# A change to a kernel

A Trainium2 kernel in raw Bass. Each change is traced through the code before it is run; then its result is given, and at the end why.

## The inputs

From the reference program:

~~~python
kernel_name = 'mk_adj_ffn_d2_adj_r2_2837a0'
~~~

The reference program's inputs, by name, type and shape:

~~~text
x: float32 [128, 128, 128]
adj: int32 [128, 128]
L0_gnn_W: float32 [128, 128]
L0_gnn_a: float32 [256, 1]
L0_ffn_Wg: float32 [128, 8]
L0_ffn_bg: float32 [8]
L0_ffn_bias: float32 [8]
L0_ffn_W1: float32 [8, 128, 256]
L0_ffn_b1: float32 [8, 256]
L0_ffn_W2: float32 [8, 256, 128]
L0_ffn_b2: float32 [8, 128]
L1_gnn_W: float32 [4, 128, 32]
L1_gnn_a: float32 [4, 64]
L1_ffn_gate_w: float32 [128, 8]
L1_ffn_gate_b: float32 [8]
L1_ffn_W1: float32 [8, 128, 256]
L1_ffn_b1: float32 [8, 256]
L1_ffn_W2: float32 [8, 256, 128]
L1_ffn_b2: float32 [8, 128]
~~~

## The kernel

This version passes the check below. Parts that the changes do not touch are left out, as marked.

~~~python
from contextlib import ExitStack
import concourse.bass as bass
from concourse import mybir
F32 = mybir.dt.float32
BF16 = mybir.dt.bfloat16
I32 = mybir.dt.int32
U32 = mybir.dt.uint32
ALU = mybir.AluOpType
ACT = mybir.ActivationFunctionType
AX_X = mybir.AxisListType.X
P = 128
QG = 4
TQ = 8
RQ = 4
NE = 8
HID = 256
PAIRS = [(a, b) for a in range(NE) for b in range(a + 1, NE)]
NPAIR = len(PAIRS)
ROW = P + 5
# ... lines 20 to 22 left out
EPS = 1e-5
ALPHA = 0.2
MASKED = -9.0e15
NEVER = -3.0e38
def build_program(nc, x, adj, gnn_w, gnn_a, gate_w, gate_b, w1, b1, w2, b2, consts, out):
    NG = x.shape[0]
    NQ = NG // QG
    NB = NQ // RQ
    RG = QG * RQ
# ... lines 32 to 41 stand in the diff
        def sb(name, shape, dt=F32):
            return ctx.enter_context(nc.sbuf_tensor(name, shape, dt))
        def sem(name):
            return ctx.enter_context(nc.semaphore(name))
        X = sb("X", [P, NG, ROW])
        ident = sb("ident", [P, P])
# ... lines 48 to 53 left out
        W = [sb(f"W{l}", [P, P]) for l in range(2)]
        WT = [sb(f"WT{l}", [P, P]) for l in range(2)]
        A = [sb(f"A{l}", [P, 2, HEADS[l]]) for l in range(2)]
        wa1 = [sb(f"wa1_{l}", [P, HEADS[l], P]) for l in range(2)]
        wa2 = [sb(f"wa2_{l}", [P, HEADS[l], P]) for l in range(2)]
        Wg = [sb(f"Wg{l}", [P, NE]) for l in range(2)]
        gb_in = sb("gb_in", [P, 3, NE])
        gbias = [sb(f"gbias{l}", [P, NE]) for l in range(2)]
# ... lines 62 to 73 stand in the diff
        nmx = two("nmx", [P, 4])
        negm = [sb(f"negm{k}", [P, 4]) for k in range(4)]
        rel = two("rel", [P, 4 * P])
        es = two("es", [P, 4 * P])
        ps = two("ps", [P, 4 * P])
        pT = two("pT", [P, 4 * P])
        rowsum = [sb(f"rowsum{k}", [P, QG * max(HEADS)]) for k in range(4)]
# ... lines 81 to 83 left out
        ex = two("ex", [P, QG * P])
        xn2 = two("xn2", [P, QG, P])
        xn2T = two("xn2T", [P, QG * P])
        lg = sb("lg", [P, RG, NE])
        m1 = sb("m1", [P, RG])
        lm = sb("lm", [P, RG, NE])
        EX = sb("EX", [P, RG, NE])
# ... lines 91 to 96 stand in the diff
        code = sb("code", [P, RG])
        den = sb("den", [P, RG])
        cw = sb("cw", [P, RG, NE])
        cwh = sb("cwh", [P, RG, NE])
        pc = sb("pc", [P, (RG + 1) * NPAIR], BF16)
        slm = sb("slm", [P, RG, NPAIR])
        slotf = sb("slotf", [P, RG])
# ... lines 104 to 106 left out
        revidx, pow2, pow2x2 = (cst[:, k * NE:(k + 1) * NE] for k in range(3))
        pairconst, region, grow_region, grow_lower, grow_upper = (
# ... lines 109 to 114 left out
        wpair = sb("wpair", [P, RG, 2])
# ... lines 116 to 133 left out
        ya = two("ya", [P, P])
        yo = [sb(f"yo{k}", [P, P]) for k in range(4)]
        bank = [ctx.enter_context(nc.psum_tensor(f"bank{k}", [P, 512], F32)) for k in range(8)]
        T_, H_, E_, PT_, O_, G_ = bank[0], bank[1], bank[2:4], bank[4], bank[5:7], bank[7]
        XT_, HH_, Y_ = bank[0:2], bank[2:6], bank[6:8]
        consts_in, consts_dve, consts_pool = sem("consts_in"), sem("consts_dve"), sem("consts_pool")
# ... lines 140 to 148 stand in the diff
        pT_done, pT_copied, o_done = sem("pT_done"), sem("pT_copied"), sem("o_done")
        rinv_done, hp_done, mn_done, ex_done = sem("rinv_done"), sem("hp_done"), sem("mn_done"), sem("ex_done")
        pos_added, resid_done = sem("pos_added"), sem("resid_done")
        x2T_done, x2T_copied, logits_done, lg_done = sem("x2T_done"), sem("x2T_copied"), sem("logits_done"), sem("lg_done")
        route, lm_done, EX_done, pc_done = sem("route"), sem("lm_done"), sem("EX_done"), sem("pc_done")
        ranks_done, slots_done, scattered = sem("ranks_done"), sem("slots_done"), sem("scattered")
        plan, tvals_done, tableT_done, table_done = sem("plan"), sem("tvals_done"), sem("tableT_done"), sem("table_done")
        padded, absorbed = sem("padded"), sem("absorbed")
        staged_upper = sem("staged_upper")
        xs_in = [sem(f"xs_in{k}") for k in range(TQ)]
        xsn_done, staged, xsT_done, xsT_copied = sem("xsn_done"), sem("staged"), sem("xsT_done"), sem("xsT_copied")
        hh_done, act_done, y_done, ya_done, yo_done = sem("hh_done"), sem("act_done"), sem("y_done"), sem("ya_done"), sem("yo_done")
        y_out = [sem(f"y_out{k}") for k in range(4)]
        base_reset, placing = sem("base_reset"), sem("placing")
# ... lines 163 to 171 stand in the diff
                step(t, t % RQ, t // RQ)
        def tile_steps(eng, step, tail):
            for t in range(TQ):
                step(t, t % TQ, 0)
            with eng.Fori(1, NT // TQ) as b:
# ... lines 177 to 182 left out
        def there(t, lag, n):
            return not isinstance(t, int) or 0 <= t - lag < n
        def wait(eng, s, value):
            if not isinstance(value, int) or value > 0:
                eng.wait_ge(s, value)
# ... lines 188 to 199 left out
        def graph(q, g, lo, hi):
            if isinstance(q, int):
                return X[:, QG * q + g, lo:hi]
            return X[:, bass.ds(q * QG + g, 1), lo:hi].rearrange("p a d -> p (a d)")
# ... lines 204 to 207 left out
        def each(t, n):
            return t.unsqueeze(2).to_broadcast([P, t.shape[1], n])
        def along(t, k):
            return t.unsqueeze(1).to_broadcast([P, k, t.shape[1]])
# ... lines 212 to 216 left out
        def _(sp):
# ... lines 218 to 238 left out
            for l in range(2):
# ... lines 240 to 254 left out
                sp.wait_ge(plan, (l + 1) * PLAN_LINKS)
                sp.wait_ge(scattered, 16 * NG * (l + 1))
                zero_ends(sp, range(0, NPAIR, 2))
                sp.wait_ge(padded, 16 * (NPAIR * (l + 1) + 1))
                sp.wait_ge(table_done, l + 1)
# ... lines 260 to 270 left out
        def _(pool):
# ... lines 272 to 284 left out
            pool.memset(ident[:, :], 0.0).then_inc(consts_pool, 1)
# ... lines 286 to 289 left out
                               pattern=[[-1, P]], channel_multiplier=1)
            pool.affine_select(out=lower[:, :], in_=lower[:, :], compare_op=ALU.is_ge, fill=1.0, base=0,
                               pattern=[[-1, P]], channel_multiplier=1).then_inc(consts_pool, 1)
            def pool_held(s, value):
# ... lines 294 to 339 stand in the diff
                        pool_held(yo_done, NT * l + t + 1)
                        pool.indirect_dma_start(result, bass.IndirectOffsetOnAxis(
                            ap=xs[j][:, ROW - 1:ROW].bitcast(U32), axis=0), yo[j % 4][:, :], None,
                            bounds_check=NG * P - 1, oob_is_err=False).then_inc(y_out[j % 4], 16)
                tile_steps(pool, store_rows, 0)
        @block.tensor
        def _(pe):
            pe.wait_ge(consts_pool, 4)
            pe.wait_ge(consts_in, 16 * N_CONSTS)
            for l in range(2):
                mm = pe.transpose(bank[l][:, 0:P], W[l][:, :], ident[:, :])
            mm.then_inc(setup_pe, 1)
            pe.wait_ge(setup_act, 2)
            for l in range(2):
                for c in range(2):
                    mm = pe.matmul(bank[2 + 2 * l + c][:, 0:HEADS[l] * P], WT[l][:, :], each(A[l][:, c, :], P),
                                   start=True, stop=True)
            mm.then_inc(setup_pe, 1)
            pe.wait_ge(setup_act, 6)
            pe.wait_ge(consts_dve, 3)
            for l in range(2):
                H = HEADS[l]
                hs = P // H
# ... lines 363 to 370 stand in the diff
                    mm.then_inc(xT_done, 1)
                def project(t, j):
                    if not there(t, 1, NQ):
                        return
                    G = l * NQ + t - 1
                    wait(pe, h_copied, G)
                    pe.wait_ge(xT_copied, G + 1)
                    for g in range(QG):
                        mm = pe.matmul(H_[:, g * P:(g + 1) * P], xnT[(j - 1) % 2][:, g * P:(g + 1) * P], W[l][:, :],
                                       start=True, stop=True)
                    mm.then_inc(h_done, 1)
                def scores(t, j, u0):
                    q, ph, u, n, exists = unit(l, t, j, u0, "scores")
# ... lines 384 to 387 left out
                    wait(pe, e_done, n - 1)
                    pe.matmul(e[:, :], identb[:, :], along(maskneg[:, :], 4), start=True, stop=False)
                    if l == 0:
                        pe.matmul(e[:, :], wa2[0][:, 0, :], xT[:, :], start=False, stop=False)
                        for g in range(QG):
                            mm = pe.matmul(e[:, g * P:(g + 1) * P], xT[:, g * P:(g + 1) * P], wa1[0][:, 0, :],
                                           start=False, stop=(g == QG - 1))
                    else:
                        xg = xT[:, u * P:(u + 1) * P]
                        pe.matmul(e[:, :], xg, wa1[1][:, :, :], start=False, stop=False)
                        for h in range(H):
                            mm = pe.matmul(e[:, h * P:(h + 1) * P], wa2[1][:, h, :], xg,
                                           start=False, stop=(h == H - 1))
                    mm.then_inc(s_done, 1)
                def turn(t, j, u0):
                    q, ph, u, n, exists = unit(l, t, j, u0, "turn")
# ... lines 404 to 407 left out
                    for i in range(4):
                        mm = pe.transpose(PT_[:, i * P:(i + 1) * P], ps[k][:, i * P:(i + 1) * P], ident[:, :])
                    mm.then_inc(pT_done, 1)
                def mix(t, j, u0):
                    q, ph, u, n, exists = unit(l, t, j, u0, "mix")
                    if not exists:
                        return
                    G = l * NQ + q
                    k = ph % 2 if l == 0 else u % 2
                    if u == 0:
                        pe.wait_ge(h_copied, G + 1)
                        wait(pe, hp_done, G - 1)
                    pe.wait_ge(pT_copied, n + 1)
                    for i in range(4):
                        p_i = pT[k][:, i * P:(i + 1) * P]
                        if l == 0:
                            c = slice(i * P, (i + 1) * P)
                        else:
                            c = slice(u * P + i * hs, u * P + (i + 1) * hs)
# ... lines 427 to 456 stand in the diff
                                       start=False, stop=(s == RG))
                    mm.then_inc(ranks_done, 1)
# ... lines 459 to 471 stand in the diff
                            turn(t, j, u)
# ... lines 473 to 484 stand in the diff
                    mm = pe.transpose(T_[0:3, c * P:(c + 1) * P], tvals[:, c, :], ident[:, :])
                mm.then_inc(tableT_done, 1)
                def tile(t, j, b):
                    T = NT * l + t
                    if there(t, 0, NT):
                        pe.wait_ge(xsn_done, T + 1)
                        pe.transpose(XT_[j % 2][:, 0:P], xsn[j % 4][:, :], ident[:, :]).then_inc(xsT_done, 1)
                    if there(t, 1, NT):
# ... lines 493 to 496 left out
                        for c in range(4):
                            mm = pe.matmul(HH_[k][:, c * P:(c + 1) * P],
                                           wst[k][:, c // 2, (c % 2) * P:(c % 2 + 1) * P], xsT[k % 2][:, :],
                                           start=True, stop=True)
                        mm.then_inc(hh_done, 1)
                    if there(t, 2, NT):
                        k = (j - 2) % 4
                        wait(pe, yo_done, T - 3)
                        pe.wait_ge(act_done, T - 1)
                        for e in range(2):
# ... lines 507 to 509 left out
                            for c in range(2):
                                mm = pe.matmul(y, hh[k % 2][:, 2 * e + c, :],
                                               wst[k][:, e, SECOND + c * P:SECOND + (c + 1) * P],
                                               start=False, stop=(c == 1))
                        mm.then_inc(y_done, 1)
                tile_steps(pe, tile, 2)
        @block.scalar
        def _(act):
            act.preload_act_table_set("exp_and_others")
            act.wait_ge(setup_pe, 1)
            for l in range(2):
                act.activation(WT[l][:, :], bank[l][:, 0:P], ACT.Copy).then_inc(setup_act, 1)
            act.wait_ge(setup_pe, 2)
            for l in range(2):
                for c, wa in enumerate((wa1, wa2)):
                    act.activation(wa[l][:, :, :].rearrange("p h d -> p (h d)"),
                                   bank[2 + 2 * l + c][:, 0:HEADS[l] * P], ACT.Copy).then_inc(setup_act, 1)
            for l in range(2):
                H = HEADS[l]
                def copy_xT(t, j):
                    if there(t, 1, NQ):
                        act.wait_ge(xT_done, l * NQ + t)
                        act.activation(xnT[(j - 1) % 2][:, :], T_[:, :], ACT.Copy).then_inc(xT_copied, 1)
                def copy_h(t, j):
                    if there(t, 1, NQ):
                        act.wait_ge(h_done, l * NQ + t)
                        act.activation(hsb[(j - 1) % 4][:, :], H_[:, :], ACT.Copy).then_inc(h_copied, 1)
                def rectify(t, j, u0):
                    q, ph, u, n, exists = unit(l, t, j, u0, None)
                    if exists:
                        k = ph % 2 if l == 0 else u % 2
                        act.wait_ge(max_done, n + 1)
                        act.activation(rel[k][:, :], E_[k][:, :], ACT.Relu, scale=1.0 - ALPHA).then_inc(rel_done, 1)
                def exps(t, j, u0):
                    q, ph, u, n, exists = unit(l, t, j, u0, "exps")
                    if exists:
                        k = ph % 2 if l == 0 else u % 2
                        act.wait_ge(e_done, n + 1)
                        for i in range(4):
                            ins = act.activation(ps[k][:, i * P:(i + 1) * P], es[k][:, i * P:(i + 1) * P], ACT.Exp,
                                                 bias=negm[ph if l == 0 else u][:, i:i + 1],
                                                 accum_out=rowsum[ph][:, 4 * u + i:4 * u + i + 1])
                        ins.then_inc(p_done, 1)
                def copy_pT(t, j, u0):
                    q, ph, u, n, exists = unit(l, t, j, u0, "turn")
                    if exists:
                        k = ph % 2 if l == 0 else u % 2
                        act.wait_ge(pT_done, n + 1)
                        act.activation(pT[k][:, :], PT_[:, :], ACT.Copy).then_inc(pT_copied, 1)
                def exp_neg(t, j):
                    if there(t, 4, NQ):
# ... lines 561 to 594 stand in the diff
                            copy_pT(t, j, u)
                            if u == 0:
                                copy_x2T(t, j)
                            elif u == 1:
                                copy_xT(t, j)
                            elif u == 2:
                                exp_neg(t, j)
# ... lines 602 to 608 stand in the diff
                act.wait_ge(scattered, 16 * NG * (l + 1))
                zero_ends(act, range(1, NPAIR, 2))
                func = ACT.Gelu if l else ACT.Relu
                act.wait_ge(experts_in, 16 * 3 * NE * (l + 1))
                act.wait_ge(packed, (l + 1) * PACK_LINKS)
                act.wait_ge(table_done, l + 1)
                def tile(t, j, b):
                    T = NT * l + t
                    if there(t, 0, NT):
                        col = slice(t, t + 1) if isinstance(t, int) else bass.ds(t, 1)
                        expert = act.value_load(table[2:3, col], min_val=0, max_val=NE - 1)
                        act.activation(wst[j % 4][:, 1, :], experts[:, bass.ds(expert, 1), :].rearrange(
                            "p a c -> p (a c)"), ACT.Copy).then_inc(staged_upper, 1)
                        act.wait_ge(xsT_done, T + 1)
                        act.activation(xsT[j % 2][:, :], XT_[j % 2][:, 0:P], ACT.Copy).then_inc(xsT_copied, 1)
                    if there(t, 1, NT):
                        k = (j - 1) % 4
                        act.wait_ge(hh_done, T)
                        for c in range(4):
                            ins = act.activation(hh[k % 2][:, c, :], HH_[k][:, c * P:(c + 1) * P], func,
                                                 bias=wst[k][:, c // 2, HID + c % 2:HID + c % 2 + 1])
                        ins.then_inc(act_done, 1)
# ... lines 631 to 634 left out
        def _(dve):
            def linker(s, before, links):
                done = [0]
                def run(ins):
                    done[0] += 1
                    assert done[0] <= links
                    ins.then_inc(s, 1)
                    dve.wait_ge(s, before + done[0])
                return run
            def held(s, value):
                dve.wait_ge(s, value)
                dve.sem_inc(absorbed, 1)
            dve.wait_ge(consts_in, 16 * N_CONSTS)
            dve.tensor_scalar(maskneg[:, :], adj_i[:, :], 0, MASKED, ALU.is_le, ALU.mult).then_inc(consts_dve, 1)
            dve.tensor_tensor(gbias[0][:, :], gb_in[:, 0, :], gb_in[:, 1, :], ALU.add).then_inc(consts_dve, 1)
            dve.tensor_copy(gbias[1][:, :], gb_in[:, 2, :]).then_inc(consts_dve, 1)
# ... lines 651 to 665 stand in the diff
                    if not exists:
                        return
                    k = ph % 2 if l == 0 else u % 2
                    dve.wait_ge(s_done, n + 1)
                    dve.tensor_reduce(nmx[k][:, :], E_[k][:, :].rearrange("p (b c) -> p b c", b=4), AX_X, ALU.max,
# ... lines 671 to 674 left out
                def leaky(t, j, u0):
                    q, ph, u, n, exists = unit(l, t, j, u0, "leaky")
# ... lines 677 to 680 left out
                    dve.scalar_tensor_tensor(es[k][:, :], E_[k][:, :], ALPHA, rel[k][:, :], ALU.mult,
                                             ALU.add).then_inc(e_done, 1)
                def weigh(t, j):
                    if not there(t, 4, NQ):
                        return
                    G = l * NQ + t - 4
                    k = j % 2
                    dve.wait_ge(o_done, t - 3 if l == 0 else NQ + (t - 3) * QG)
                    dve.reciprocal(rinv[:, 0:QG * H], rowsum[j][:, 0:QG * H]).then_inc(rinv_done, 1)
                    dve.wait_ge(rinv_done, G + 1)
                    dve.tensor_tensor(hp[k][:, :].rearrange("p (b c) -> p b c", b=QG * H),
                                      O_[j % 2][:, :].rearrange("p (b c) -> p b c", b=QG * H),
                                      each(rinv[:, 0:QG * H], P // H), ALU.mult).then_inc(hp_done, 1)
                    dve.wait_ge(hp_done, G + 1)
                    dve.tensor_scalar(mn[k][:, :], hp[k][:, :], 0.0, None, ALU.min).then_inc(mn_done, 1)
                def residual(t, j):
# ... lines 697 to 699 left out
                    G = l * NQ + q
                    k = j % 2
                    h3 = hp[k][:, :].rearrange("p (g d) -> p g d", g=QG)
                    dve.scalar_tensor_tensor(h3, h3, 0.0, xcols(q, 0, P), ALU.max, ALU.add).then_inc(pos_added, 1)
                    dve.wait_ge(pos_added, G + 1)
# ... lines 705 to 768 stand in the diff
                    ranks = G_[:, 0:RG * NPAIR].rearrange("p (g c) -> p g c", g=RG)
                    link(dve.tensor_tensor(slm[:, :, :], ranks, along(base[:, :], RG), ALU.add))
                    link(dve.tensor_tensor(slm[:, :, :], slm[:, :, :],
                                           pc[:, 0:RG * NPAIR].rearrange("p (g c) -> p g c", g=RG), ALU.mult))
                    link(dve.tensor_reduce(slotf[:, :], slm[:, :, :], AX_X, ALU.add))
                    dve.tensor_scalar(of_batch(idx_rows[l], b), slotf[:, :], 1.0, None, ALU.mult)
                    dve.tensor_tensor(base[:, :], base[:, :], G_[:, RG * NPAIR:(RG + 1) * NPAIR],
                                      ALU.add).then_inc(slots_done, 1)
                def step(t, j, B):
# ... lines 778 to 787 stand in the diff
                        for u in range(4):
# ... lines 789 to 798 stand in the diff
                            else:
                                choose(t, j, B)
                link = linker(packed, l * PACK_LINKS, PACK_LINKS)
                dve.wait_ge(b2_in, 16 * (l + 1))
# ... lines 803 to 807 left out
                link(dve.scalar_tensor_tensor(b2_rows[:, :], b2_part[:, 1, :], ident[0:3, 1:2], b2_rows[:, :],
                                            ALU.mult, ALU.add))
                link(dve.scalar_tensor_tensor(experts[0:3, :, LAST:PACK].bitcast(BF16),
                                            b2_part[:, 2, :].rearrange("p (e d) -> p e d", e=NE), ident[0:3, 2:3],
                                            b2_rows[:, :].rearrange("p (e d) -> p e d", e=NE), ALU.mult, ALU.add))
                if l:
# ... lines 814 to 820 stand in the diff
                link(V.tensor_copy(base_i[:, :], base[:, :]))
                link(V.tensor_tensor(cnt[:, :], base[:, :], region, ALU.subtract))
                link(V.tensor_scalar(cnt_i[:, :], cnt[:, :], float(P - 1), None, ALU.add))
                link(V.tensor_scalar(cnt_j[:, :], cnt_i[:, :], P.bit_length() - 1, None, ALU.arith_shift_right))
                link(V.tensor_copy(ntile[:, :], cnt_j[:, :]))
                link(V.tensor_tensor_scan(cum[:, :], ones_pair[:, :], ntile[:, :], 0.0, ALU.mult, ALU.add))
# ... lines 827 to 837 left out
                V.scalar_tensor_tensor(tvals[:, :, 0], tstart[:, :], float(P), tvals[:, :, 0], ALU.mult,
                                       ALU.add).then_inc(tvals_done, 1)
                V.wait_ge(tableT_done, l + 1)
                V.tensor_copy(table[:, :], T_[0:3, 0:TB]).then_inc(table_done, 1)
                V.wait_ge(experts_in, 16 * 3 * NE * (l + 1))
                V.wait_ge(table_done, l + 1)
                def tile(t, j, b):
                    T = NT * l + t
                    if there(t, 0, NT):
# ... lines 847 to 849 left out
                        dve.tensor_scalar(xsn[j % 4][:, :], xs[j][:, 0:P], xs[j][:, P:P + 1], xs[j][:, P + 1:P + 2],
                                          ALU.subtract, ALU.mult).then_inc(xsn_done, 1)
                        dve.tensor_copy(wst[j % 4][:, 0, :], experts[:, bass.ds(expert, 1), :].rearrange(
                            "p a c -> p (a c)")).then_inc(staged, 1)
                    if there(t, 3, NT):
                        k = (j - 3) % 4
                        row = xs[(j - 3) % TQ]
                        wait(dve, y_out[k], (b * 2 + ((j - 3) // 4 + in_slot(k, 4) * l)) * 16)
                        dve.wait_ge(y_done, T - 2)
                        dve.scalar_tensor_tensor(ya[k % 2][:, :], Y_[k % 2][:, 0:P], row[:, P + 2:P + 3],
                                                 row[:, 0:P], ALU.mult, ALU.add).then_inc(ya_done, 1)
# ... lines 861 to 864 left out
def shape_constants(np, n_graphs):
    cap = n_graphs * P + P
    e = np.arange(NE)
    lo, hi = np.array(PAIRS).T
# ... lines 869 to 895 left out
~~~

## The check

Each version is built for the chip and then run in the instruction-level simulator with its race detector on. The run must end, and the outputs must be finite and agree with the reference within bounds. A version can fail by a data race, a semaphore race, a deadlock, NaN or inf, wrong values, a read of memory that it has not written, or a refusal by the build. The simulator fills memory that was never written with NaN and refuses most reads of bytes that still belong to an earlier tile.

## Change 1, to the kernel above

~~~diff
--- before.py
+++ after.py
@@ -32,10 +32,11 @@
     NT = NG + NPAIR - 1
     CAP = NG * P + P
     HEADS = (1, gnn_w[1].shape[0])
+    MOMENTS = NQ + 5
     N_CONSTS = 7 + len(gate_b) + 2 * HEADS[1]
-    ROUTE_LINKS, PLACE_LINKS, PLAN_LINKS, PACK_LINKS = 23, 3, 21, 8
+    ROUTE_LINKS, PLACE_LINKS, PLAN_LINKS, PACK_LINKS = 24, 3, 21, 8
     TB = 2 * P
-    assert NT <= TB and NB >= 3 and P % HEADS[1] == 0
+    assert NT <= TB and NB >= 4 and P % HEADS[1] == 0
     rows_dram = nc.dram_tensor("rows_by_pair", (NPAIR * CAP + P, ROW), F32).ap()
     between = nc.dram_tensor("between_blocks", (NG, P, P), F32).ap()
     with ExitStack() as ctx:
@@ -62,12 +63,10 @@
         experts = sb("experts", [P, NE, PACK])
         def two(name, shape, dt=F32):
             return [sb(f"{name}{k}", shape, dt) for k in range(2)]
-        mv = two("mv", [P, QG, 2])
-        mv2 = two("mv2", [P, QG, 2])
-        st = two("st", [P, QG, 6])
-        st2 = two("st2", [P, QG, 6])
+        mv = two("mv", [P, 2, QG, 2])
+        st = two("st", [P, 2, QG, 6])
         shift2 = two("shift2", [P, QG])
-        neghalf = sb("neghalf", [P, QG])
+        neghalf = sb("neghalf", [P, 2 * QG])
         xn = two("xn", [P, QG, P])
         xnT = two("xnT", [P, QG * P])
         hsb = [sb(f"hsb{k}", [P, QG * P]) for k in range(4)]
@@ -91,6 +90,7 @@
         eq = sb("eq", [P, RG, NE])
         c1 = sb("c1", [P, RG])
         oh = sb("oh", [P, RG, NE])
+        lgb = sb("lgb", [P, RG, NE])
         l2 = sb("l2", [P, RG, NE])
         sel = sb("sel", [P, RG, NE])
         tmp8 = sb("tmp8", [P, RG, NE])
@@ -140,9 +140,8 @@
         setup_pe, setup_act = sem("setup_pe"), sem("setup_act")
         experts_in, b2_in, packed = sem("experts_in"), sem("b2_in"), sem("packed")
         x_in = [sem(f"x_in{j}") for j in range(RQ)]
-        moments, rstd, xn_ready = sem("moments"), sem("rstd"), sem("xn_ready")
-        moments2, rstd2, xn2_ready = sem("moments2"), sem("rstd2"), sem("xn2_ready")
-        stats_done, stats2_done, eps_added = sem("stats_done"), sem("stats2_done"), sem("eps_added")
+        stats_done, moments, eps_added, rstd = sem("stats_done"), sem("moments"), sem("eps_added"), sem("rstd")
+        xn_ready, xn2_ready, centred2 = sem("xn_ready"), sem("xn2_ready"), sem("centred2")
         xT_done, xT_copied, h_done, h_copied = sem("xT_done"), sem("xT_copied"), sem("h_done"), sem("h_copied")
         s_done, max_done, negm_done = sem("s_done"), sem("max_done"), sem("negm_done")
         rel_done, e_done, p_done = sem("rel_done"), sem("e_done"), sem("p_done")
@@ -163,9 +162,9 @@
         centred, shifted, shift2_done = sem("centred"), sem("shifted"), sem("shift2_done")
         block = ctx.enter_context(nc.Block())
         def attention_steps(eng, step, tail):
-            for t in range(2 * RQ):
+            for t in range(3 * RQ):
                 step(t, t % RQ, t // RQ)
-            with eng.Fori(2, NB) as b:
+            with eng.Fori(3, NB) as b:
                 for j in range(RQ):
                     step(b * RQ + j, j, b)
             for t in range(NQ, NQ + tail):
@@ -294,46 +293,48 @@
                 if not isinstance(value, int) or value > 0:
                     pool.wait_ge(s, value)
                     pool.sem_inc(absorbed, 1)
-            n_eps = [0]
-            def deviations(m, done, ready, n):
-                pool.wait_ge(done, n)
-                pool.tensor_scalar(m[:, :, 1], m[:, :, 1], EPS, None, ALU.add).then_inc(eps_added, 1)
-                n_eps[0] += 1
-                pool.wait_ge(eps_added, n_eps[0])
-                pool.tensor_tensor(m[:, :, 1], m[:, :, 1], neghalf[:, :], ALU.pow).then_inc(ready, 1)
-                pool.wait_ge(ready, n)
-            def normalise(l, q):
+            def deviations(l, t, lo, hi):
+                n = l * MOMENTS + t + 1
+                var = mv[t % 2][:, lo:hi, :, 1].rearrange("p n g -> p (n g)")
+                pool.wait_ge(moments, n)
+                pool.tensor_scalar(var, var, EPS, None, ALU.add).then_inc(eps_added, 1)
+                pool.wait_ge(eps_added, n)
+                pool.tensor_tensor(var, var, neghalf[:, 0:(hi - lo) * QG], ALU.pow).then_inc(rstd, 1)
+                pool.wait_ge(rstd, n)
+            def normalise(n, m, q, xn_, centred_, n_centred, ready, used):
+                wait(pool, used, n - 2)
+                pool.tensor_tensor(xn_[:, :, :], X[:, QG * q:QG * q + QG, 0:P], each(m[:, :, 0], P),
+                                   ALU.subtract).then_inc(centred_, 1)
+                pool.wait_ge(centred_, n_centred)
+                pool.tensor_tensor(xn_[:, :, :], xn_[:, :, :], each(m[:, :, 1], P), ALU.mult).then_inc(ready, 1)
+            def row_moments(l, q, m):
                 n = l * NQ + q + 1
-                m = mv[q % 2]
-                deviations(m, moments, rstd, n)
-                wait(pool, xT_done, n - 2)
-                pool.tensor_tensor(xn[q % 2][:, :, :], X[:, QG * q:QG * q + QG, 0:P], each(m[:, :, 0], P),
-                                   ALU.subtract).then_inc(centred, 1)
-                pool.wait_ge(centred, n)
-                pool.tensor_tensor(xn[q % 2][:, :, :], xn[q % 2][:, :, :], each(m[:, :, 1], P),
-                                   ALU.mult).then_inc(xn_ready, 1)
-            def row_moments(l, q):
-                n = l * NQ + q + 1
-                m = mv2[q % 2]
-                deviations(m, moments2, rstd2, n)
-                pool.tensor_copy(X[:, QG * q:QG * q + QG, P:P + 2], m[:, :, :])
+                pool.tensor_copy(X[:, QG * q:QG * q + QG, P:P + 2], m)
+                if l:
+                    normalise(n, m, q, xn2[q % 2], centred2, q + 1, xn2_ready, x2T_done)
+                    return
                 pool.tensor_tensor(shift2[q % 2][:, :], m[:, :, 0], m[:, :, 1], ALU.mult).then_inc(shifted, 1)
                 pool.wait_ge(shifted, n)
                 pool.tensor_scalar(shift2[q % 2][:, :], shift2[q % 2][:, :], -1.0, None,
                                    ALU.mult).then_inc(shift2_done, 1)
             for l in range(2):
-                for t in range(NQ + 4 * RQ):
-                    if t < NQ:
-                        normalise(l, t)
-                    if 0 <= t - 4 < NQ:
-                        row_moments(l, t - 4)
-                    b, part = divmod(t - 12, RQ)
+                for t in range(NQ + 15):
+                    first, second = t < NQ, 0 <= t - 5 < NQ
+                    if first or second:
+                        deviations(l, t, 0 if first else 1, 2 if second else 1)
+                    if first:
+                        normalise(l * NQ + t + 1, mv[t % 2][:, 0, :, :], t, xn[t % 2], centred, l * NQ + t + 1,
+                                  xn_ready, xT_done)
+                    if second:
+                        row_moments(l, t - 5, mv[t % 2][:, 1, :, :])
+                    b, part = divmod(t - 15, RQ)
                     if 0 <= b < NB:
                         pool.wait_ge(slots_done, l * NB + b + 1)
                         for n in range(RG * b + QG * part, RG * b + QG * part + QG):
                             pool.indirect_dma_start(rows_dram,
                                                     bass.IndirectOffsetOnAxis(ap=idx_rows[l][:, n:n + 1], axis=0),
                                                     X[:, n, :], None).then_inc(scattered, 16)
+                pool.wait_ge(table_done, l + 1)
                 result = (out if l else between).rearrange("g p d -> (g p) d")
                 def store_rows(t, j, b):
                     if there(t, 0, NT):
@@ -363,8 +364,8 @@
                 def transposes(t, j):
                     if not there(t, 1, NQ):
                         return
-                    if there(t, 5, NQ):
-                        pe.wait_ge(x2T_copied, l * NQ + t - 4)
+                    if there(t, 6, NQ):
+                        pe.wait_ge(x2T_copied, l * NQ + t - 5)
                     pe.wait_ge(xn_ready, l * NQ + t)
                     for g in range(QG):
                         mm = pe.transpose(T_[:, g * P:(g + 1) * P], xn[(j - 1) % 2][:, g, :], ident[:, :])
@@ -427,30 +428,30 @@
                         mm = pe.matmul(O_[ph % 2][:, c], p_i, hsb[ph][:, c], start=True, stop=True)
                     mm.then_inc(o_done, 1)
                 def transposes2(t, j):
-                    if not there(t, 5, NQ):
-                        return
-                    pe.wait_ge(xn2_ready, l * NQ + t - 4)
+                    if not there(t, 6, NQ):
+                        return
+                    pe.wait_ge(xn2_ready, l * NQ + t - 5)
                     for g in range(QG):
-                        mm = pe.transpose(T_[:, g * P:(g + 1) * P], xn2[(j - 5) % 2][:, g, :], ident[:, :])
+                        mm = pe.transpose(T_[:, g * P:(g + 1) * P], xn2[j % 2][:, g, :], ident[:, :])
                     mm.then_inc(x2T_done, 1)
                 def logits(t, j, B):
-                    if not there(t, 5, NQ):
-                        return
-                    G = l * NQ + t - 5
+                    if not there(t, 6, NQ):
+                        return
+                    G = l * NQ + t - 6
                     wait(pe, lg_done, G)
-                    if j == 3 and not (isinstance(t, int) and B < 2):
-                        pe.wait_ge(slots_done, l * NB + B - 1)
+                    if j == 2 and not (isinstance(t, int) and B < 3):
+                        pe.wait_ge(slots_done, l * NB + B - 2)
                     pe.wait_ge(x2T_copied, G + 1)
                     for g in range(QG):
                         mm = pe.matmul(G_[:, 480 + g * NE:480 + (g + 1) * NE],
-                                       xn2T[(j - 5) % 2][:, g * P:(g + 1) * P], Wg[l][:, :], start=True, stop=True)
+                                       xn2T[j % 2][:, g * P:(g + 1) * P], Wg[l][:, :], start=True, stop=True)
                     mm.then_inc(logits_done, 1)
                 def ranks(t, j, B):
-                    if j != 2 or not there(t, 10, NQ):
+                    if j != 2 or not there(t, 14, NQ):
                         return
                     width = (RG + 1) * NPAIR
-                    pe.wait_ge(pc_done, l * NB + B - 1)
-                    pe.wait_ge(lg_done, l * NQ + (min(t - 5, NQ) if isinstance(t, int) else t - 5))
+                    pe.wait_ge(pc_done, l * NB + B - 2)
+                    pe.wait_ge(lg_done, l * NQ + (min(t - 6, NQ) if isinstance(t, int) else t - 6))
                     pe.matmul(G_[:, 0:width], lower[:, :], pc[:, :], start=True, stop=False)
                     for s in range(1, RG + 1):
                         mm = pe.matmul(G_[:, s * NPAIR:width], onesb[:, :], pc[:, 0:width - s * NPAIR],
@@ -459,13 +460,13 @@
                 def step(t, j, B):
                     if l == 0:
                         turn(t, j, 0)
+                        ranks(t, j, B)
                         transposes2(t, j)
                         mix(t, j, 0)
                         transposes(t, j)
-                        logits(t, j, B)
                         project(t, j)
                         scores(t, j, 0)
-                        ranks(t, j, B)
+                        logits(t, j, B)
                     else:
                         for u in range(4):
                             mix(t, j, u)
@@ -473,12 +474,13 @@
                             scores(t, j, u)
                             if u == 0:
                                 transposes2(t, j)
+                                ranks(t, j, B)
                             elif u == 1:
                                 transposes(t, j)
-                                logits(t, j, B)
                             elif u == 2:
                                 project(t, j)
-                                ranks(t, j, B)
+                            else:
+                                logits(t, j, B)
                 attention_steps(pe, step, 11)
                 pe.wait_ge(tvals_done, l + 1)
                 for c in range(2):
@@ -561,34 +563,33 @@
                         act.wait_ge(mn_done, l * NQ + t - 3)
                         act.activation(ex[j % 2][:, :], mn[j % 2][:, :], ACT.Exp).then_inc(ex_done, 1)
                 def normalise2(t, j):
-                    if there(t, 5, NQ):
-                        k = (j - 5) % 2
-                        act.wait_ge(shift2_done, l * NQ + t - 4)
+                    if there(t, 6, NQ):
+                        k = j % 2
+                        act.wait_ge(shift2_done, l * NQ + t - 5)
                         for g in range(QG):
-                            ins = act.activation(xn2[k][:, g, :], graph(t - 5, g, 0, P), ACT.Identity,
-                                                 bias=shift2[k][:, g:g + 1], scale=mv2[k][:, g, 1:2])
+                            ins = act.activation(xn2[k][:, g, :], graph(t - 6, g, 0, P), ACT.Identity,
+                                                 bias=shift2[k][:, g:g + 1], scale=mv[1 - k][:, 1, g, 1:2])
                         ins.then_inc(xn2_ready, 1)
                 def copy_x2T(t, j):
-                    if there(t, 5, NQ):
-                        act.wait_ge(x2T_done, l * NQ + t - 4)
-                        act.activation(xn2T[(j - 5) % 2][:, :], T_[:, :], ACT.Copy).then_inc(x2T_copied, 1)
+                    if there(t, 6, NQ):
+                        act.wait_ge(x2T_done, l * NQ + t - 5)
+                        act.activation(xn2T[j % 2][:, :], T_[:, :], ACT.Copy).then_inc(x2T_copied, 1)
                 def exp_logits(t, j, B):
-                    if j == 1 and there(t, 9, NQ):
+                    if j == 3 and there(t, 11, NQ):
                         act.wait_ge(lm_done, l * NB + B - 1)
                         act.activation(EX[:, :, :], lm[:, :, :], ACT.Exp).then_inc(EX_done, 1)
                 def step(t, j, B):
                     if l == 0:
+                        copy_pT(t, j, 0)
                         normalise2(t, j)
-                        copy_pT(t, j, 0)
+                        rectify(t, j, 0)
                         copy_x2T(t, j)
+                        exp_neg(t, j)
                         copy_xT(t, j)
-                        rectify(t, j, 0)
-                        exp_neg(t, j)
                         copy_h(t, j)
                         exps(t, j, 0)
                         exp_logits(t, j, B)
                     else:
-                        normalise2(t, j)
                         for u in range(4):
                             rectify(t, j, u)
                             exps(t, j, u)
@@ -602,7 +603,7 @@
                             else:
                                 copy_h(t, j)
                                 exp_logits(t, j, B)
-                attention_steps(act, step, 10)
+                attention_steps(act, step, 8)
                 if l:
                     act.preload_act_table_set("gelu_and_others")
                 act.wait_ge(plan, (l + 1) * PLAN_LINKS)
@@ -651,15 +652,22 @@
             dve.wait_ge(consts_pool, 4)
             for l in range(2):
                 H = HEADS[l]
-                def first_moments(t, j, B):
-                    if not there(t, 0, NQ):
-                        return
-                    held(x_in[j], (B + (l * NB + 1)) * 16)
-                    for g in range(QG):
-                        dve.bn_stats(st[j % 2][:, g, :], graph(t, g, 0, P)).then_inc(stats_done, 1)
-                    held(stats_done, (l * NQ + t + 1) * QG)
-                    for g in range(QG):
-                        ins = dve.bn_aggr(mv[j % 2][:, g, :], st[j % 2][:, g, :])
+                def norm_moments(t, j, B):
+                    norms = [(0, t)] * there(t, 0, NQ) + [(1, t - 5)] * there(t, 5, NQ)
+                    if not norms:
+                        return
+                    if there(t, 0, NQ):
+                        held(x_in[j], (B + (l * NB + 1)) * 16)
+                    if there(t, 5, NQ):
+                        held(resid_done, l * NQ + t - 4)
+                    for i, q in norms:
+                        for g in range(QG):
+                            ins = dve.bn_stats(st[j % 2][:, i, g, :], graph(q, g, 0, P))
+                    ins.then_inc(stats_done, 1)
+                    held(stats_done, l * MOMENTS + t + 1)
+                    for i, q in norms:
+                        for g in range(QG):
+                            ins = dve.bn_aggr(mv[j % 2][:, i, g, :], st[j % 2][:, i, g, :])
                     ins.then_inc(moments, 1)
                 def maxima(t, j, u0):
                     q, ph, u, n, exists = unit(l, t, j, u0, None)
@@ -705,64 +713,64 @@
                     dve.wait_ge(ex_done, G + 1)
                     dve.scalar_tensor_tensor(xcols(q, 0, P), ex[k][:, :].rearrange("p (g d) -> p g d", g=QG), -1.0,
                                              h3, ALU.add, ALU.add).then_inc(resid_done, 1)
-                    held(resid_done, G + 1)
-                    for g in range(QG):
-                        dve.bn_stats(st2[k][:, g, :], graph(q, g, 0, P)).then_inc(stats2_done, 1)
-                    held(stats2_done, (G + 1) * QG)
-                    for g in range(QG):
-                        ins = dve.bn_aggr(mv2[k][:, g, :], st2[k][:, g, :])
-                    ins.then_inc(moments2, 1)
                 def take_logits(t, j):
-                    if not there(t, 6, NQ):
-                        return
-                    ph = (j - 6) % 4
-                    dve.wait_ge(logits_done, l * NQ + t - 5)
+                    if not there(t, 7, NQ):
+                        return
+                    ph = (j - 7) % 4
+                    dve.wait_ge(logits_done, l * NQ + t - 6)
                     dve.tensor_tensor(lg[:, QG * ph:QG * ph + QG, :],
                                       G_[:, 480:480 + QG * NE].rearrange("p (g e) -> p g e", g=QG),
                                       along(gbias[l][:, :], QG), ALU.add).then_inc(lg_done, 1)
+                def first_of(link, values, peak, onehot):
+                    link(dve.tensor_tensor(eq[:, :, :], values, each(peak, NE), ALU.is_equal))
+                    link(dve.tensor_tensor(eq[:, :, :], eq[:, :, :], along(revidx, RG), ALU.mult))
+                    link(dve.tensor_reduce(c1[:, :], eq[:, :, :], AX_X, ALU.max))
+                    link(dve.tensor_tensor(onehot, eq[:, :, :], each(c1[:, :], NE), ALU.is_equal))
                 def choose(t, j, B):
-                    if j != 1 or not there(t, 9, NQ):
-                        return
-                    b = B - 2
+                    V = dve
+                    back = 2 if j >= 2 else 3
+                    if not there(t, {2: 10, 3: 11, 0: 12, 1: 13}[j], NQ):
+                        return
+                    b = B - back
                     N = l * NB + b
-                    link = linker(route, N * ROUTE_LINKS, ROUTE_LINKS)
-                    V = dve
-                    V.wait_ge(lg_done, (N + 1) * RQ)
-                    link(V.tensor_reduce(m1[:, :], lg[:, :, :], AX_X, ALU.max))
-                    V.tensor_tensor(lm[:, :, :], lg[:, :, :], each(m1[:, :], NE), ALU.subtract).then_inc(lm_done, 1)
-                    def first_of(values, peak, onehot):
-                        link(V.tensor_tensor(eq[:, :, :], values, each(peak, NE), ALU.is_equal))
-                        link(V.tensor_tensor(eq[:, :, :], eq[:, :, :], along(revidx, RG), ALU.mult))
-                        link(V.tensor_reduce(c1[:, :], eq[:, :, :], AX_X, ALU.max))
-                        link(V.tensor_tensor(onehot, eq[:, :, :], each(c1[:, :], NE), ALU.is_equal))
-                    first_of(lg[:, :, :], m1[:, :], oh[:, :, :])
-                    link(V.scalar_tensor_tensor(l2[:, :, :], oh[:, :, :], NEVER, lg[:, :, :], ALU.mult, ALU.add))
-                    link(V.tensor_reduce(m1[:, :], l2[:, :, :], AX_X, ALU.max))
-                    first_of(l2[:, :, :], m1[:, :], sel[:, :, :])
-                    link(V.tensor_tensor(sel[:, :, :], sel[:, :, :], oh[:, :, :], ALU.add))
-                    link(V.tensor_tensor(tmp8[:, :, :], sel[:, :, :], along(pow2, RG), ALU.mult))
-                    link(V.tensor_reduce(code[:, :], tmp8[:, :, :], AX_X, ALU.add))
-                    V.tensor_tensor(pc[:, 0:RG * NPAIR].rearrange("p (g c) -> p g c", g=RG), along(pairconst, RG),
-                                    each(code[:, :], NPAIR), ALU.is_equal).then_inc(pc_done, 1)
-                    V.wait_ge(EX_done, N + 1)
-                    link(V.tensor_tensor(tmp8[:, :, :], sel[:, :, :], EX[:, :, :], ALU.mult))
-                    link(V.tensor_reduce(den[:, :], (EX if l else tmp8)[:, :, :], AX_X, ALU.add))
-                    link(V.reciprocal(den[:, :], den[:, :]))
-                    link(V.tensor_tensor(cw[:, :, :], tmp8[:, :, :], each(den[:, :], NE), ALU.mult))
-                    link(V.tensor_tensor(cwh[:, :, :], along(pow2x2, RG), each(code[:, :], NE), ALU.is_gt))
-                    link(V.tensor_tensor(cwh[:, :, :], cwh[:, :, :], cw[:, :, :], ALU.mult))
-                    link(V.tensor_reduce(wpair[:, :, 1], cwh[:, :, :], AX_X, ALU.add))
-                    link(V.tensor_tensor(cw[:, :, :], cw[:, :, :], cwh[:, :, :], ALU.subtract))
-                    link(V.tensor_reduce(wpair[:, :, 0], cw[:, :, :], AX_X, ALU.add))
-                    V.tensor_scalar(xcols_of_batch(b, P + 2, P + 4), wpair[:, :, :], 1.0, None, ALU.mult)
+                    done = {2: 0, 3: 6, 0: 12, 1: 17}[j]
+                    link = linker(route, N * ROUTE_LINKS + done, ROUTE_LINKS - done)
+                    if j == 2:
+                        V.wait_ge(lg_done, (N + 1) * RQ)
+                        link(V.tensor_scalar(lgb[:, :, :], lg[:, :, :], 1.0, None, ALU.mult))
+                        link(V.tensor_reduce(m1[:, :], lgb[:, :, :], AX_X, ALU.max))
+                        V.tensor_tensor(lm[:, :, :], lgb[:, :, :], each(m1[:, :], NE), ALU.subtract).then_inc(lm_done, 1)
+                        first_of(link, lgb[:, :, :], m1[:, :], oh[:, :, :])
+                    elif j == 3:
+                        link(V.scalar_tensor_tensor(l2[:, :, :], oh[:, :, :], NEVER, lgb[:, :, :], ALU.mult, ALU.add))
+                        link(V.tensor_reduce(m1[:, :], l2[:, :, :], AX_X, ALU.max))
+                        first_of(link, l2[:, :, :], m1[:, :], sel[:, :, :])
+                    elif j == 0:
+                        link(V.tensor_tensor(sel[:, :, :], sel[:, :, :], oh[:, :, :], ALU.add))
+                        link(V.tensor_tensor(tmp8[:, :, :], sel[:, :, :], along(pow2, RG), ALU.mult))
+                        link(V.tensor_reduce(code[:, :], tmp8[:, :, :], AX_X, ALU.add))
+                        V.tensor_tensor(pc[:, 0:RG * NPAIR].rearrange("p (g c) -> p g c", g=RG), along(pairconst, RG),
+                                        each(code[:, :], NPAIR), ALU.is_equal).then_inc(pc_done, 1)
+                        V.wait_ge(EX_done, N + 1)
+                        link(V.tensor_tensor(tmp8[:, :, :], sel[:, :, :], EX[:, :, :], ALU.mult))
+                        link(V.tensor_reduce(den[:, :], (EX if l else tmp8)[:, :, :], AX_X, ALU.add))
+                    else:
+                        link(V.reciprocal(den[:, :], den[:, :]))
+                        link(V.tensor_tensor(cw[:, :, :], tmp8[:, :, :], each(den[:, :], NE), ALU.mult))
+                        link(V.tensor_tensor(cwh[:, :, :], along(pow2x2, RG), each(code[:, :], NE), ALU.is_gt))
+                        link(V.tensor_tensor(cwh[:, :, :], cwh[:, :, :], cw[:, :, :], ALU.mult))
+                        link(V.tensor_reduce(wpair[:, :, 1], cwh[:, :, :], AX_X, ALU.add))
+                        link(V.tensor_tensor(cw[:, :, :], cw[:, :, :], cwh[:, :, :], ALU.subtract))
+                        link(V.tensor_reduce(wpair[:, :, 0], cw[:, :, :], AX_X, ALU.add))
+                        V.tensor_scalar(xcols_of_batch(b, P + 2, P + 4), wpair[:, :, :], 1.0, None, ALU.mult)
                 def xcols_of_batch(b, lo, hi):
                     if isinstance(b, int):
                         return X[:, RG * b:RG * b + RG, lo:hi]
                     return X[:, bass.ds(b * RG, RG), lo:hi]
                 def place(t, j, B):
-                    if j != 3 or not there(t, 11, NQ):
-                        return
-                    b = B - 2
+                    if j != 2 or not there(t, 14, NQ):
+                        return
+                    b = B - 3
                     N = l * NB + b
                     link = linker(placing, N * PLACE_LINKS, PLACE_LINKS)
                     dve.wait_ge(ranks_done, N + 1)
@@ -778,10 +786,10 @@
                     if l == 0:
                         maxima(t, j, 0)
                         weigh(t, j)
-                        place(t, j, B)
                         take_logits(t, j)
                         leaky(t, j, 0)
-                        first_moments(t, j, B)
+                        place(t, j, B)
+                        norm_moments(t, j, B)
                         residual(t, j)
                         choose(t, j, B)
                     else:
@@ -789,10 +797,10 @@
                             leaky(t, j, u)
                             maxima(t, j, u)
                             if u == 0:
+                                take_logits(t, j)
+                                norm_moments(t, j, B)
+                            elif u == 1:
                                 place(t, j, B)
-                                take_logits(t, j)
-                            elif u == 1:
-                                first_moments(t, j, B)
                                 weigh(t, j)
                             elif u == 2:
                                 residual(t, j)
@@ -814,7 +822,7 @@
                     dve.wait_ge(padded, 16 * (NPAIR + 1))
                 dve.tensor_copy(base[:, :], region).then_inc(base_reset, 1)
                 dve.wait_ge(base_reset, l + 1)
-                attention_steps(dve, step, 12)
+                attention_steps(dve, step, 11)
                 link = linker(plan, l * PLAN_LINKS, PLAN_LINKS)
                 V = dve
                 V.wait_ge(slots_done, (l + 1) * NB)
~~~

### Trace

1. Hunks in order.
- Constants: `MOMENTS = NQ + 5`, `ROUTE_LINKS` 23 to 24, assert `NB >= 4`.
- SBUF: `mv`, `st` become `[P, 2, QG, ...]`; `mv2`, `st2` go; `neghalf` doubles; `lgb` is added.
- Semaphores: `moments2`, `rstd2`, `stats2_done` go; `centred2` comes.
- `attention_steps`: prologue 12 steps, `Fori(3, NB)`.
- Pool: one `deviations` per step, second norm at lag 5, `xn2` made on Pool in layer 1, scatters at lag 15, a wait on `table_done`.
- PE: second transposes and logits at lag 6, ranks at lag 14; order changed; banks `T_`, `G_`.
- ACT: `normalise2` only in layer 0; `EX` at j=3; tail 8; order changed.
- DVE: `norm_moments` joins both norms; `choose` split over four steps; `place` at j=2; tail 11.

2. Link count. j=2: copy, max, four of `first_of` = 6. j=3: 1+1+4 = 6, total 12. j=0: three, then two = 5, total 17. j=1: seven, total 24. `done = {2: 0, 3: 6, 0: 12, 1: 17}` matches, so each linker's first wait is exact.

3. Batch indices. Batch 0: j=2 at t=10 (B=2, back 2, b=0), t=11 (b=0), t=12 (B=3, back 3, b=0), t=13, `place` at t=14 (B-3=0). The loop starts at t=12, so symbolic `there` is true only where the lag is met: j=0 gives 12, j=1 gives 13, j=2 gives 14. Last batch: j=2 at NQ+6, j=3 at NQ+7, then NQ+8, NQ+9, `place` at NQ+10. Tail 11 ends at NQ+10. ACT tail 8 ends at NQ+7, where `exp_logits` has its last turn; its count there is B-1 = NB. PE ranks at NQ+10 waits for `pc_done` B-2 = NB. All agree.

4. `moments`. Steps t = 0..NQ+4 all have at least one norm: NQ+5 increments per layer, equal to `MOMENTS`. Pool's `first or second` is true on the same steps, so `eps_added` and `rstd` use n = l*MOMENTS+t+1 correctly. `[(0, t)] * there(...)` multiplies a list by a bool, which is legal. The slice `mv[:, lo:hi, :, 1]` has g step 2 count 4 and n step 8: it merges to one dimension of 8. `stats_done` now rises on the last `bn_stats` only; VectorE is strict FIFO by the Trainium skill's PSUM page, so the last completion follows the earlier ones.

5. Is the X that the second norm reads complete? `held(resid_done, l*NQ + t - 4)` asks for q=t-5. `residual`'s lag lines are left out, but `ex_done`, `G = l * NQ + q` and `exp_neg` at lag 4 put it at step t-1. The held wait names the right count.

6. Can DVE overwrite `mv[t%2]` at t+2 while Pool or ACT still reads step t's values? In layer 0 ACT reads `mv[1 - k][:, 1, g, 1:2]` at t+1 for q=t-5, which is the buffer of step t. It increments `xn2_ready`, PE `transposes2(t+1)` and `logits(t+1)` follow, and `take_logits(t+2)` waits `logits_done` l*NQ+t-4, exactly G=t-5. In both layers `take_logits` stands before `norm_moments`. Pool's reads precede `shift2_done` (or layer 1's `xn2_ready`) and so lie on that chain. For t<5 only part 0 exists; `maxima` at t+2 waits for scores. The `unit` lags are left out, but scores issued late in PE step t+1 follow `transposes(t+1)`, which waited for `xn_ready` of q=t. This is closed as far as the printed lines reach.

7. `shift2` and `xn2`. ACT at t reads `shift2[t%2]` for q=t-6, of the same parity. Pool rewrites that slot for q=t-4 after `moments` of step t+1, which follows `take_logits(t+1)` and hence logits of t-6. Layer 1: Pool waits `x2T_done` n-2 = NQ+q-1, meaning q-2 has left the slot. `centred2` counts q+1, starting only in layer 1.

8. `xn2_ready` has two incrementers, ACT then Pool. Can they mix? Pool ends layer 0 having waited `slots_done` for the last batch, which needs every logit and so every ACT increment. The phases are ordered.

9. `T_` in layer 1: `xn2_ready` no longer carries ACT's order. Does `transposes2(t)` overwrite `T_` before `copy_xT(t-1)` read it? `project(t-1)` on PE waits `xT_copied` for that data, earlier in PE order. In the tail, where `project` is absent, `logits(t-1)` waits `x2T_copied`. `transposes(t)` itself waits `x2T_copied` l*NQ+t-5. No gap.

10. `G_`. `ranks(t)` waits `lg_done` t-6, covering logits(t-1) as read by `take_logits(t)`. `logits(t)` at j=2 waits `slots_done` B-2; `place` at that step makes N+1 = l*NB+B-2. At t=NQ+2, B=NB: place b=NB-3 gives NB-2. Logits end at NQ+5, so the later ranks meet none. PE and DVE never share the bank unordered, and ranks precede logits in both layers.

11. Batch buffers. `lg` is copied to `lgb` at t=10 before `take_logits(11)` rewrites it. `lm` is rewritten at 14, after `EX_done` was waited at 12. `EX` is rewritten at ACT step 15 after the new `lm_done`, itself after DVE's reads at 12. `pc` is rewritten at 16, after `place(14)` waited `ranks_done`. `tmp8`, `code` and `den` carry from 12 to 13 and change at 16.

12. Deadlock in layer 0. PE: turn, ranks, transposes2. `copy_pT(t)` needs turn only; `normalise2` needs Pool step t-1. `ranks` needs `take_logits(t)`, behind `weigh(t)`, which needs `o_done` for t-4. If mix of t-4 were in PE step t after ranks, a cycle would arise. Similarly `rectify(t)` before `copy_x2T(t)` needs scores issued before `transposes(t)`. The lags are in left-out lines. `copy_pT` heading the ACT step with `exps` late in it, and `maxima` heading DVE's step with `scores` late on PE, fit scores at 1, exps at 2, turn and mix at 3, so both sources come from step t-1. This remains the unproved point.

13. Layer 1: `take_logits` (u=0) needs logits(t-1); ranks (u=0) needs it; `place` (u=1) needs ranks; logits (u=3) needs `place`. No cycle is printed. Pool's `slots_done` at t=15 needs DVE step 14. The added `table_done` wait needs plan work that does not depend on Pool's store loop.

14. Scatters: t = 15..NQ+14 cover all NB batches. `xcols_of_batch` is written at 13 and precedes `slots_done`; moments columns of q were written at Pool step q+5, long before. `neghalf`'s fill lies in left-out lines; the wider tile is sound if it is filled whole. `NB >= 4` depends on NG. Space grows only by about 0.5 KiB (`lgb`), with the merged `mv` and `st` level.

15. Weighing: every count, slot and bank traced meets its wait. The riskiest new access is `mv` reused at t+2, closed by `take_logits`'s wait on `logits_done`. The residual doubts are the hidden unit lags, the `neghalf` fill and NB. The forecast is a pass.

Verdict before the run: it passes the check (chance of passing: 82 in 100).

### Result

The version passed the check.

## Why change 1 passed

A near version deadlocked:

~~~text
DeadlockException: Deadlock detected!
simulate(): machine quiescent with 61 timeline(s) still parked — deadlock:
  core 0 I-11477: parked on SemWait { wait: SyncWait { sync_type: semaphore, id: 126, ant_name: Some("rel_done"), wait_mode: sem_ge_imm, wait_value: Some(50), wait_reg: None }, receive_overhead_ns: 7 }
  core 0 I-2470: parked on SemWait { wait: SyncWait { sync_type: semaphore, id: 118, ant_name: Some("centred2"), wait_mode: sem_ge_imm, wait_value: Some(33), wait_reg: None }, receive_overhead_ns: 35 }
[cut]
~~~

From that version to this one:

~~~diff
--- before.py
+++ after.py
@@ -302,9 +302,9 @@
                 pool.tensor_tensor(var, var, neghalf[:, 0:(hi - lo) * QG], ALU.pow).then_inc(rstd, 1)
                 pool.wait_ge(rstd, n)
-            def normalise(n, m, q, xn_, centred_, ready, used):
+            def normalise(n, m, q, xn_, centred_, n_centred, ready, used):
                 wait(pool, used, n - 2)
                 pool.tensor_tensor(xn_[:, :, :], X[:, QG * q:QG * q + QG, 0:P], each(m[:, :, 0], P),
                                    ALU.subtract).then_inc(centred_, 1)
-                pool.wait_ge(centred_, n)
+                pool.wait_ge(centred_, n_centred)
                 pool.tensor_tensor(xn_[:, :, :], xn_[:, :, :], each(m[:, :, 1], P), ALU.mult).then_inc(ready, 1)
             def row_moments(l, q, m):
@@ -312,5 +312,5 @@
                 pool.tensor_copy(X[:, QG * q:QG * q + QG, P:P + 2], m)
                 if l:
-                    normalise(n, m, q, xn2[q % 2], centred2, xn2_ready, x2T_done)
+                    normalise(n, m, q, xn2[q % 2], centred2, q + 1, xn2_ready, x2T_done)
                     return
                 pool.tensor_tensor(shift2[q % 2][:, :], m[:, :, 0], m[:, :, 1], ALU.mult).then_inc(shifted, 1)
@@ -324,5 +324,6 @@
                         deviations(l, t, 0 if first else 1, 2 if second else 1)
                     if first:
-                        normalise(l * NQ + t + 1, mv[t % 2][:, 0, :, :], t, xn[t % 2], centred, xn_ready, xT_done)
+                        normalise(l * NQ + t + 1, mv[t % 2][:, 0, :, :], t, xn[t % 2], centred, l * NQ + t + 1,
+                                  xn_ready, xT_done)
                     if second:
                         row_moments(l, t - 5, mv[t % 2][:, 1, :, :])
~~~

The easiest place to break was Pool's centring wait. `normalise` now serves two norms with different histories. `centred` rises in both layers, so its count is `l * NQ + t + 1`. `centred2` rises only under `if l:`, through `row_moments`, so its count starts at 1 in layer 1. The argument `q + 1` in `normalise(n, m, q, xn2[q % 2], centred2, q + 1, xn2_ready, x2T_done)`, used by `pool.wait_ge(centred_, n_centred)`, keeps the two apart.

The near version waited with `pool.wait_ge(centred_, n)`, where `n = l * NQ + q + 1`. Its message shows I-2470 parked on `centred2` at 33. With l = 1 and q = 0 that is NQ + 1, so NQ is 32. Only one increment had been issued, and Pool, the sole incrementer, was itself waiting. The park on `rel_done` at 50 is likely downstream: past 32 layer-0 units it is the eighteenth of layer 1, in line with a pipeline that ran a few groups on and then starved of `xn2_ready`.

The rule comes from the code: a wait must not exceed the increments its semaphore can have received. The other count, `n - 2` on `x2T_done`, stays global because PE increments that in both layers.

On a chip. No chip run of this version is shown, and a pass in the simulator leaves that open.

The trace in hindsight. The forecast was right. Step 7 decided it: "`centred2` counts q+1, starting only in layer 1" is the exact count that the near version lacked. 

Step 12 rested on left-out `unit` lags and called them unproved; step 6 leaned on them in part for t below 5. Step 14 left `neghalf`'s fill and NB open. The passing run settles these for the simulator: no cycle arose and no unwritten value was reported. The message's 33 gives NQ = 32, so NB = 8, which meets `NB >= 4`.

To carry over. When one helper is made to serve two semaphores, count each semaphore's increments from the start of the program, and check that a layer in which it never rises is left out of its wait value.
